# A change to a kernel

A Trainium2 kernel in raw Bass. Each change is traced through the code before it is run; then its result is given, and at the end why.

## The inputs

The reference program's inputs, by name, type and shape:

~~~text
L0_attn_x: float32 [8, 256, 128]
L0_attn_Wq: float32 [128, 128]
L0_attn_bq: float32 [128]
L0_attn_Wkd: float32 [128, 64]
L0_attn_bkd: float32 [64]
L0_attn_Wku: float32 [32, 256]
L0_attn_bku: float32 [256]
L0_attn_Wo: float32 [128, 128]
L0_attn_bo: float32 [128]
L0_ffn_shared_w1: float32 [512, 128]
L0_ffn_shared_b1: float32 [512]
L0_ffn_shared_w2: float32 [128, 512]
L0_ffn_shared_b2: float32 [128]
L0_ffn_router_w: float32 [8, 128]
L0_ffn_router_b: float32 [8]
L0_ffn_spec_w1: float32 [8, 512, 128]
L0_ffn_spec_b1: float32 [8, 512]
L0_ffn_spec_w2: float32 [8, 128, 512]
L0_ffn_spec_b2: float32 [8, 128]
L0_c: float32 [8, 128]
L0_wmod: float32 [128, 768]
L1_attn_alpha: float32 [1, 1, 128]
L1_attn_fc_w: float32 [128, 128]
L1_attn_fc_b: float32 [128]
L1_attn_fc_r_w: float32 [128, 128]
L1_attn_fc_r_b: float32 [128]
L1_attn_fc_i_w: float32 [128, 128]
L1_attn_fc_i_b: float32 [128]
L1_attn_fc_gate_w: float32 [128, 128]
L1_attn_fc_gate_b: float32 [128]
L1_attn_norm_w: float32 [128]
L1_attn_norm2_w: float32 [128]
L1_attn_mlp_gate_w: float32 [384, 128]
L1_attn_mlp_gate_b: float32 [384]
L1_attn_mlp_fc_w: float32 [384, 128]
L1_attn_mlp_fc_b: float32 [384]
L1_attn_out_w: float32 [128, 384]
L1_attn_out_b: float32 [128]
L1_ffn_Wg: float32 [128, 8]
L1_ffn_W1: float32 [8, 128, 256]
L1_ffn_W3: float32 [8, 128, 256]
L1_ffn_W2: float32 [8, 256, 128]
L1_c: float32 [8, 128]
L1_wmod: float32 [128, 768]
~~~

## The kernel

This version passes the check below. Parts that the changes do not touch are left out, as marked.

~~~python
import concourse.bass as bass
from concourse import mybir
from contextlib import ExitStack
TOK, D, BATCHES, SEQ = 2048, 128, 8, 256
BLK, NBLK = 512, 4
HEADS, HD, GROUPS = 16, 8, 4
UNITS = BATCHES * GROUPS
E0, F0 = 9, 512
E1, F1 = 8, 256
SCALE = HD ** -0.5
MASKED = -1e30
VECS = dict(bo=1, bq=4, bk=4, q_sign=1, q_keep=1, k_sign=1, k_keep=1, b1=4 * E0, pb=4, gb=3, fb=3,
            outb=1, alpha=1, norm=1, norm2=1, bkd=1, c=16, prio=8)
MATS = dict(wkd=64, wq=512, wo=512, router=8, wg=8, l1=4 * 128 + 3 * 384)
def columns(widths):
    at, out = 0, {}
    for name, width in widths.items():
        out[name] = at
        at += width
    return out, at
VAT, VN = columns(VECS)
MAT_AT, MN = columns(MATS)
def build(nc, xT, wmod, vecs, mats, kmats, rows, b2, w0, w1, comb0, comb1, outT):
    f32, r32, bf16 = mybir.dt.float32, mybir.dt.float32r, mybir.dt.bfloat16
    ALU, ACT, AX = mybir.AluOpType, mybir.ActivationFunctionType, mybir.AxisListType
    ctx = ExitStack()
    with ctx:
        def sb(name, shape, dt=f32):
            return ctx.enter_context(nc.sbuf_tensor(name, shape, dt))
        def sem(name):
            return ctx.enter_context(nc.semaphore(name))
        def f(ap):
            return ap.bitcast(f32)
        def blk(tile, t, n=BLK):
            return tile[:, t * n:(t + 1) * n]
        X = sb("X", [128, TOK])
        HN = sb("HN", [128, TOK])
        HH = sb("HH", [128, TOK], r32)
        HL = sb("HL", [128, TOK], r32)
        XC = sb("XC", [128, TOK])
        STAT = sb("STAT", [128, TOK])
        AR = sb("AR", [128, 17408])
        RA = sb("RA", [128, 8192], r32)
        WS = sb("WS", [128, 1024])
        WH = sb("WH", [128, 2, 1024], r32)
        WL = sb("WL", [128, 2, 1024], r32)
        V = sb("V", [128, VN])
        M = sb("M", [128, MN])
        LH = sb("LH", [128, MATS["l1"]], r32)
        LL = sb("LL", [128, MATS["l1"]], r32)
        KM = sb("KM", [64, 640])
        ROWS = sb("ROWS", [128, 136])
        B2 = sb("B2", [E0, 128])
        MOD = sb("MOD", [128, 2, 6, 8])
        MC = sb("MC", [128, 2, 2, 8])
        GS = sb("GS", [128, 2, 2, 8])
        GA = sb("GA", [128, 2, 2, 8])
        MG = sb("MG", [128, 2, 2, 8])
        BI = sb("BI", [128, 2, 4])
        SC = sb("SC", [128, 16])
        CON = sb("CON", [128, 4])
        OND = sb("OND", [128, 128])
        IDF = sb("IDF", [128, 128])
        IDB = sb("IDB", [128, 128], bf16)
        MQ = sb("MQ", [128, 256])
        MKK = sb("MKK", [128, 128], bf16)
        SP = sb("SP", [128, 4])
        PS = ctx.enter_context(nc.psum_tensor("PS", [128, 8, 512], f32))
        def vec(name, i=0):
            return V[:, VAT[name] + i:VAT[name] + i + 1]
        def mat(name, i=0, n=128):
            return M[:, MAT_AT[name] + i * n:MAT_AT[name] + (i + 1) * n]
        WMOD = AR[:, 0:1536]
        ON = AR[:, 0:8192].rearrange("p (g n) -> p g n", g=4)
        LAT = AR[0:64, 8192:10240]
        VALL = AR[:, 10240:12288].rearrange("p (i c) -> p i c", i=16)
        PR = AR[:, 12288:15360].rearrange("p (r j n) -> p r j n", r=2, j=4)
        VX = AR[:, 15360:17408].rearrange("p (b k n) -> p b k n", b=2, k=2)
        QKX = RA[:, 0:2048].rearrange("p (g k n) -> p g k n", g=4, k=2)
        QX, KX = QKX[:, :, 0, :], QKX[:, :, 1, :]
        QM = RA[:, 2048:2560].rearrange("p (r n) -> p r n", r=2)
        QKR = RA[:, 2560:3072].rearrange("p (k n) -> p k n", k=2)
        MASKED_S = STAT[:, 0:1024].rearrange("p (q j n) -> p q j n", q=2, j=2)
        QKT = sb("QKT", [128, 2, 256])
        KEPT = sb("KEPT", [128, 2, 4])
        SIGNED = sb("SIGNED", [128, 2, 4])
        NM = sb("NM", [128, 8])
        MP = sb("MP", [128, 2, 128], r32)
        OT = sb("OT", [128, 2, 256])
        SU = sb("SU", [128, 2, 256])
        G = AR[:, 0:2048].rearrange("p (c n) -> p c n", c=4)
        SG = AR[:, 2048:3072].rearrange("p (c n) -> p c n", c=2)
        YW = AR[:, 3072:4096].rearrange("p (r n) -> p r n", r=2)
        ACC = AR[:, 4096:6144]
        WB = AR[:, 6144:10240].rearrange("p (r n) -> p r n", r=2)
        CT = AR[:, 10240:12288]
        GH = RA[:, 0:4096].rearrange("p (r c n) -> p r c n", r=2, c=4)
        GL = RA[:, 4096:8192].rearrange("p (r c n) -> p r c n", r=2, c=4)
        R_, I_, GATE, HS, A_, SA = (AR[:, 2048 * i:2048 * (i + 1)] for i in range(6))
        H2 = AR[:, 12288:14336]
        GG = AR[:, 14336:15872].rearrange("p (c n) -> p c n", c=3)
        PF = AR[:, 15872:17408].rearrange("p (c n) -> p c n", c=3)
        RT = {n: AR[:, 12288 + 128 * i:12416 + 128 * i].rearrange("p (i e) -> p i e", e=8)
              for i, n in enumerate(("lg", "e", "k1", "k2", "e2", "w"))}
        RM = {n: sb("RM_" + n, [128, 16]) for n in ("m", "m1", "km1", "m2", "km2", "den")}
        COMB = sb("COMB", [128, 16, E0])
# ... lines 107 to 131 left out
        def moe_sems(n):
            names = ("logits", "lg", "exps", "rstep", "comb", "combT", "ct", "stored", "b2_psum", "acc_init",
                     "w_in", "split", "wb_in0", "wb_in1", "h", "act", "prod", "gh", "lo", "y", "ymul", "acc")
            return {k: sem(f"moe{n}_{k}") for k in names}
        moe = [moe_sems(0), moe_sems(1)]
        block = ctx.enter_context(nc.Block())
        def values_of(b0, kt, a, b):
            return VX[:, b0 % 2, kt, :].rearrange("p (h c) -> p h c", c=32)[:, :, a:b]
        def centred(k):
            return {0: 0, 1: 1, 2: 2, 5: 3}[k]
        turns = [(2, 0), (2, 1), (3, 0), (2, 2), (3, 1), (2, 3), (3, 2), (3, 3)]
        def norm_at(k, t):
            return 8 + turns.index((k, t)) if k in (2, 3) else 4 * k + t
        projected = [(p, t) for t in range(NBLK) for p in (0, 1, 3)] + [(2, t) for t in range(NBLK)]
        def evacuated(i):
            return sum(p != 3 for p, _ in projected[:i + 1])
        def variance_bank(k, t):
            return 6 + t % 2 if k == 4 else 4 + norm_at(k, t) % 2
        def split_at(k):
            return {1: 0, 3: 1, 4: 2, 5: 3}[k]
        @block.sync
        def _(sp):
# ... lines 154 to 160 left out
            sp.dma_start(B2[:, :], b2).then_inc(in_rows, 16)
            for n, (w, comb, ne, width) in enumerate(((w0, comb0, E0, 1024), (w1, comb1, E1, 768))):
                s = moe[n]
                for e in range(2):
                    if e == 1:
                        sp.wait_ge(s["split"], 2)
                    elif n == 1:
                        sp.wait_ge(moe[0]["split"], 2 * E0)
                    sp.dma_start(WS[:, 0:width], w[e, :, :]).then_inc(s["w_in"], 16)
                sp.wait_ge(s["ct"], 4)
                sp.dma_start(comb, CT[0:ne, :]).then_inc(s["stored"], 16)
                sp.wait_ge(s["stored"], 16)
                for e in range(2):
                    sp.dma_start(WB[:, e, :], comb[e:e + 1, :].to_broadcast([128, TOK])).then_inc(s[f"wb_in{e}"], 16)
                def later(e, slot):
                    sp.wait_ge(s["split"], 2 * e)
                    sp.dma_start(WS[:, 0:width], w[bass.ds(e, 1), :, :].rearrange("a p n -> p (a n)")).then_inc(s["w_in"], 16)
                    sp.wait_ge(s["ymul"], 4 * e - 4)
                    sp.dma_start(WB[:, slot, :], comb[bass.ds(e, 1), :].to_broadcast([128, TOK])).then_inc(s[f"wb_in{slot}"], 16)
                with sp.Fori(0, 3) as it:
                    for u in range(2):
                        later(2 * it + 2 + u, u)
                if ne == 9:
                    later(8, 0)
            for t in range(NBLK):
# ... lines 186 to 188 left out
        @block.gpsimd
        def _(gp):
            gp.memset(CON[:, 0:1], 1e-5).then_inc(const_done, 1)
            gp.memset(CON[:, 1:2], 1e-6).then_inc(const_done, 1)
            gp.memset(CON[:, 2:3], 1.0).then_inc(const_done, 1)
            gp.memset(OND[:, :], 1.0 / D).then_inc(const_done, 1)
            for m in (IDF, IDB, MQ, MKK, MP):
                gp.memset(f(m[:]) if m is MP else m[:], 0.0).then_inc(ident_done, 1)
            gp.wait_ge(ident_done, 5)
            for m in (IDF, IDB):
                gp.affine_select(out=m[:, :], in_=m[:, :], compare_op=ALU.not_equal, fill=1.0, base=0,
                                 pattern=[[-1, 128]], channel_multiplier=1).then_inc(ident_done, 1)
            gp.affine_select(out=MQ[:, 128:256], in_=MQ[:, 128:256], compare_op=ALU.is_ge, fill=MASKED, base=0,
                             pattern=[[-1, 128]], channel_multiplier=1).then_inc(ident_done, 1)
            gp.affine_select(out=MKK[:, :], in_=MKK[:, :], compare_op=ALU.is_ge, fill=MASKED, base=0,
                             pattern=[[1, 128]], channel_multiplier=-1).then_inc(ident_done, 1)
            for b0 in range(2):
                gp.memset(VX[:, b0, :, :], 0.0).then_inc(ones_done, 1)
            gp.wait_ge(ones_done, 2)
            for b0 in range(2):
                for kt in range(2):
                    gp.memset(values_of(b0, kt, 16, 24), 1.0).then_inc(ones_done, 1)
            gp.wait_ge(in_mats, 16)
            lm = M[:, MAT_AT["l1"]:MAT_AT["l1"] + MATS["l1"]]
            gp.tensor_scalar(LH[:, :], lm, 1.0, 0.0, ALU.mult, ALU.add).then_inc(l1_split, 1)
            gp.wait_ge(l1_split, 1)
            gp.tensor_tensor(out=LL[:, :], in0=lm, in1=f(LH[:, :]), op=ALU.subtract).then_inc(l1_split, 1)
            def split_weights(n, e, slot, width):
                s = moe[n]
                gp.tensor_scalar(WH[:, slot, 0:width], WS[:, 0:width], 1.0, 0.0, ALU.mult, ALU.add)\
                  .then_inc(s["split"], 1)
                gp.wait_ge(s["split"], 2 * e + 1)
                gp.tensor_tensor(out=WL[:, slot, 0:width], in0=WS[:, 0:width], in1=f(WH[:, slot, 0:width]),
                                 op=ALU.subtract).then_inc(s["split"], 1)
            def split_hidden(k, src, t):
                if k in (3, 4):
                    gp.wait_ge(nrm_done, norm_at(k, t) + 1)
                else:
                    gp.wait_ge(hn_done, 8 * centred(k) + 2 * t + 2)
                gp.tensor_scalar(blk(HH, t), blk(src, t), 1.0, 0.0, ALU.mult, ALU.add).then_inc(hh_done, 1)
            def experts(n, ne, width):
                s = moe[n]
                def acc(m, t, e=None):
                    gp.wait_ge(s["ymul"], m + 1)
                    if e is not None:
                        gp.wait_ge(s["w_in"], 16 * (e + 1))
                        gp.wait_ge(s["y"], m + 3)
                    if not isinstance(m, int) or m > 0:
                        gp.wait_ge(s["acc"], m)
                    gp.tensor_tensor(out=blk(ACC, t), in0=blk(ACC, t), in1=YW[:, t % 2, :], op=ALU.add)\
                      .then_inc(s["acc"], 1)
                gp.wait_ge(s["acc_init"], 4)
                for m in range(8):
                    acc(m, m % 4, 2 + m // 4 if m % 4 == 1 else None)
                    if m % 4 == 1:
                        split_weights(n, 2 + m // 4, m // 4, width)
                with gp.Fori(1, 3) as it:
                    for u in range(8):
                        acc(8 * it + u, u % 4, 2 * it + 2 + u // 4 if u % 4 == 1 else None)
                        if u % 4 == 1:
                            split_weights(n, 2 * it + 2 + u // 4, u // 4, width)
                for m in range(24, 4 * ne):
                    acc(m, m % 4, 8 if m == 25 and ne == 9 else None)
                    if m == 25 and ne == 9:
                        split_weights(n, 8, 0, width)
            def join(n):
                gp.wait_ge(qk_evac, 4 * n + 4)
                if n >= 4:
                    gp.wait_ge(st_done, 2 * n - 6)
                gp.tensor_tensor(out=QKX[:, n % 4, :, :], in0=QKT[:, :, :], in1=f(QKR), op=ALU.add)\
                  .then_inc(qx_ready, 2)
            for n in range(3):
                join(n)
            for n in range(UNITS):
                if n + 3 < UNITS:
                    join(n + 3)
            gp.wait_ge(moe[0]["w_in"], 16)
            split_weights(0, 0, 0, 1024)
            for t in range(NBLK):
                split_hidden(1, HN, t)
            for c in range(4):
                gp.wait_ge(moe[0]["act"], 2 * (c + 1))
                gp.tensor_tensor(out=GL[:, 0, c, :], in0=G[:, c, :], in1=f(GH[:, 0, c, :]), op=ALU.subtract)\
                  .then_inc(moe[0]["lo"], 1)
            gp.wait_ge(moe[0]["w_in"], 32)
            split_weights(0, 1, 1, 1024)
            experts(0, E0, 1024)
            gp.wait_ge(moe[0]["y"], 4 * E0)
            for e in range(2):
                gp.wait_ge(moe[1]["w_in"], 16 * (e + 1))
                split_weights(1, e, e, 768)
            for t in range(NBLK):
                split_hidden(3, XC, t)
            for t in range(NBLK):
                split_hidden(4, XC, t)
            for t in range(NBLK):
                for c in range(3):
                    i = 3 * t + c
                    gp.wait_ge(pf_done, i + 1)
                    if t >= 2:
                        gp.wait_ge(z_psum, t - 1)
                    gp.tensor_scalar(GH[:, t % 2, c, :], PF[:, c, :], 1.0, 0.0, ALU.mult, ALU.add)\
                      .then_inc(ph_done, 1)
            for t in range(NBLK):
                split_hidden(5, HN, t)
            gp.wait_ge(x_upd, 12)
            gp.memset(ACC, 0.0).then_inc(moe[1]["acc_init"], 4)
            experts(1, E1, 768)
        @block.scalar
        def _(act):
            def square(k, src, t):
                if k in (0, 1, 2, 5):
                    act.wait_ge(cen_done, 4 * centred(k) + t + 1)
                elif k == 3:
                    act.wait_ge(hn_done, 16 + 2 * t + 2)
                else:
                    act.wait_ge(hs2_done, t + 1)
                if k > 0:
                    act.wait_ge(nrm_done, norm_at(k - 1, t) + 1)
                act.activation(blk(STAT, t), blk(src, t), ACT.Square).then_inc(sq_done, 1)
            def inverse(k, t):
                eps = CON[:, 1:2] if k in (3, 4) else CON[:, 0:1]
                at = norm_at(k, t)
                act.wait_ge(var_done, at + 1)
                act.activation(blk(STAT, t), PS[:, variance_bank(k, t), :], ACT.Ln, bias=eps).then_inc(lnv_done, 1)
                act.wait_ge(lnv_done, at + 1)
                act.activation(blk(STAT, t), blk(STAT, t), ACT.Exp, scale=-0.5).then_inc(rstd_done, 1)
            def norm_stats(k, src):
                act.preload_act_table_set("natural_log_exp_and_others")
                for t in range(NBLK):
                    square(k, src, t)
                    if t > 0:
                        inverse(k, t - 1)
                inverse(k, NBLK - 1)
            def router_exp(n):
                s = moe[n]
                act.wait_ge(s["lg"], 3)
                act.activation(RT["e"][:, :, :], RT["lg"][:, :, :], ACT.Exp).then_inc(s["exps"], 1)
# ... lines 327 to 339 left out
            def evac_proj(n, g):
                if isinstance(n, int) and n == 0:
                    act.wait_ge(qk_bias, 4)
                act.wait_ge(proj_done, n + 1)
                if not (isinstance(n, int) and n == 0):
                    act.wait_ge(qx_ready, 2 * n)
                for i, name in enumerate(("q", "k")):
                    act.activation(QKT[:, i, :], PS[:, 6, 256 * i:256 * i + 256], ACT.Identity,
                                   bias=KEPT[:, i, g:g + 1], scale=vec(name + "_keep")).then_inc(qk_evac, 1)
                    act.activation(QKR[:, i, :], PS[:, 6, 256 * i:256 * i + 256], ACT.Identity,
                                   bias=SIGNED[:, i, g:g + 1], scale=vec(name + "_sign")).then_inc(qk_evac, 1)
            def exps(n, n0):
                for h in range(2):
                    act.wait_ge(st_done, 2 * n + h + 1)
                    if n0 >= 2:
                        act.wait_ge(pv_done, n - 1)
                    act.activation(PR[:, n0 % 2, 2 * h:2 * h + 2, :], PS[:, 2 + 2 * h:4 + 2 * h, 0:384],
                                   ACT.Exp, scale=SCALE).then_inc(exp_done, 1)
            def evac_out(n, n0):
                act.wait_ge(pv_done, n + 1)
                if n0 >= 2:
                    act.wait_ge(on_done, n - 1)
                act.activation(OT[:, n0 % 2, :], PS[:, 7, 0:256], ACT.Copy).then_inc(ot_done, 1)
            def recip(n, n0):
                act.wait_ge(su_done, n + 1)
                act.activation(SU[:, n0 % 2, :], SU[:, n0 % 2, :], ACT.Ln).then_inc(ls_done, 1)
                act.wait_ge(ls_done, n + 1)
                act.activation(SU[:, n0 % 2, :], SU[:, n0 % 2, :], ACT.Exp, scale=-1.0).then_inc(rsx_done, 1)
            def step(n0, it=0):
                n = n0 + 8 * it
                if n0 >= 2:
                    evac_out(n - 2, n0 - 2)
                exps(n, n0)
                if n0 + 3 < UNITS:
                    evac_proj(n + 3, (n0 + 3) % 4)
                if n0 >= 2:
                    recip(n - 2, n0 - 2)
# ... lines 377 to 380 left out
            for n in range(4):
                step(n)
            with act.Fori(0, 3) as it:
                for u in range(8):
                    step(4 + u, it)
# ... lines 386 to 401 left out
            def gelus(m, m0, e):
                for c in range(4):
# ... lines 404 to 406 left out
                    if m0 >= 2:
                        act.wait_ge(s["y"], m - 1)
                    if m0 % 4 == 0 and c == 0:
                        act.wait_ge(bias_done, e + 1)
                    bias = BI[:, m0 // 4 % 2, c:c + 1]
                    act.activation(G[:, c, :], PS[:, c, :], ACT.Gelu_apprx_tanh, bias=bias).then_inc(s["act"], 1)
                    act.activation(GH[:, m0 % 2, c, :], PS[:, c, :], ACT.Gelu_apprx_tanh, bias=bias)\
                       .then_inc(s["act"], 1)
                    if m0 % 4 == 3 and c == 0 and m0 < 35:
                        act.activation(BI[:, (m0 // 4 + 1) % 2, :], V[:, bass.ds(VAT["b1"] + 4 * e + 4, 4)],
                                       ACT.Copy).then_inc(bias_done, 1)
            act.activation(BI[:, 0, :], V[:, VAT["b1"]:VAT["b1"] + 4], ACT.Copy).then_inc(bias_done, 1)
            for m in range(8):
                gelus(m, m, m // 4)
            with act.Fori(1, 4) as it:
                for u in range(8):
                    gelus(8 * it + u, 8 + u, 2 * it + u // 4)
# ... lines 424 to 453 left out
            def root(t):
                act.wait_ge(sa_done, 2 * t + 2)
                act.activation(blk(SA, t), blk(SA, t), ACT.Ln).then_inc(ln_done, 1)
                act.wait_ge(ln_done, t + 1)
                act.activation(blk(SA, t), blk(SA, t), ACT.Exp, scale=0.5).then_inc(sqrt_done, 1)
# ... lines 459 to 486 left out
            router_exp(1)
            s1 = moe[1]
            def silus(m, m0):
                for c in range(2):
                    act.wait_ge(s1["h"], 2 * m + c + 1)
                    if m0 >= 1:
                        act.wait_ge(s1["prod"], 2 * m - 2 + c + 1)
                    act.activation(SG[:, c, :], PS[:, c, :], ACT.Silu).then_inc(s1["act"], 1)
                    act.wait_ge(s1["prod"], 2 * m + c + 1)
                    if m0 >= 2:
                        act.wait_ge(s1["y"], m - 1)
                    act.activation(GH[:, m0 % 2, c, :], G[:, c, :], ACT.Copy).then_inc(s1["gh"], 1)
            for m in range(8):
                silus(m, m)
            with act.Fori(1, 4) as it:
                for u in range(8):
                    silus(8 * it + u, 8 + u)
        @block.vector
        def _(dve):
            def centre(k, t):
                dve.wait_ge(mean_done, 4 * centred(k) + t + 1)
                dve.tensor_tensor(out=blk(XC, t), in0=blk(X, t), in1=PS[:, t, :], op=ALU.subtract)\
                   .then_inc(cen_done, 1)
            def normalise(k, t):
                layer, which = k // 2 if k < 5 else 1, {0: 0, 1: 1, 2: 0, 5: 1}[k]
                dve.wait_ge(rstd_done, norm_at(k, t) + 1)
                dve.tensor_tensor(out=blk(HN, t), in0=blk(XC, t), in1=blk(STAT, t), op=ALU.mult)\
                   .then_inc(nrm_done, 1)
                dve.wait_ge(nrm_done, norm_at(k, t) + 1)
                for b in (2 * t, 2 * t + 1):
                    dve.tensor_scalar(blk(HN, b, SEQ), blk(HN, b, SEQ), MC[:, layer, which, b:b + 1],
                                      MOD[:, layer, 3 * which, b:b + 1], ALU.mult, ALU.add)\
                       .then_inc(hn_done, 1)
            def rms(k, src, weight, t):
                dve.wait_ge(rstd_done, norm_at(k, t) + 1)
                dve.scalar_tensor_tensor(out=blk(XC, t), in0=blk(src, t), scalar=vec(weight),
                                         in1=blk(STAT, t), op0=ALU.mult, op1=ALU.mult)\
                   .then_inc(nrm_done, 1)
            def rest(k, src, t):
                dve.wait_ge(hh_done, 4 * split_at(k) + t + 1)
                dve.tensor_tensor(out=blk(HL, t), in0=blk(src, t), in1=f(blk(HH, t)), op=ALU.subtract)\
                   .then_inc(hl_done, 1)
            def residual_acc(n, s, ne, t):
                dve.wait_ge(s["acc"], 4 * ne - 3 + t)
                for b in (2 * t, 2 * t + 1):
                    ins = dve.scalar_tensor_tensor(out=blk(X, b, SEQ), in0=blk(ACC, b, SEQ),
                                                   scalar=MG[:, n, 1, b:b + 1], in1=blk(X, b, SEQ),
                                                   op0=ALU.mult, op1=ALU.add)
                ins.then_inc(x_upd, 1)
            def route(n, ne):
                s = moe[n]
                count = [0]
# ... lines 539 to 541 left out
                def each(x):
                    return x.unsqueeze(2).to_broadcast([128, 16, 8])
                def link(ins, name="rstep"):
                    count[0] += name == "rstep"
                    ins.then_inc(s[name], 1)
                    if name == "rstep":
                        dve.wait_ge(s[name], count[0])
                dve.wait_ge(s["logits"], 1)
                lp = PS[:, 7, 0:128].rearrange("p (i e) -> p i e", e=8)
                if n == 0:
                    rb = ROWS[:, 128:136].unsqueeze(1).to_broadcast([128, 16, 8])
                    dve.wait_ge(in_rows, 32)
                    dve.tensor_tensor(out=lg, in0=lp, in1=rb, op=ALU.add).then_inc(s["lg"], 1)
                else:
                    dve.tensor_copy(lg, lp).then_inc(s["lg"], 1)
                dve.wait_ge(s["lg"], 1)
                dve.tensor_reduce(m, lg, axis=AX.X, op=ALU.max).then_inc(s["lg"], 1)
                dve.wait_ge(s["lg"], 2)
                dve.tensor_tensor(out=lg, in0=lg, in1=each(m), op=ALU.subtract).then_inc(s["lg"], 1)
                dve.wait_ge(s["exps"], 1)
                link(dve.tensor_reduce(m1, e, axis=AX.X, op=ALU.max))
                link(dve.tensor_tensor(out=k1, in0=e, in1=each(m1), op=ALU.is_equal))
                link(dve.tensor_tensor(out=k1, in0=k1, in1=prio, op=ALU.mult))
                link(dve.tensor_reduce(km1, k1, axis=AX.X, op=ALU.max))
                link(dve.tensor_tensor(out=k1, in0=k1, in1=each(km1), op=ALU.is_equal))
                link(dve.scalar_tensor_tensor(out=e2, in0=k1, scalar=-2.0, in1=e, op0=ALU.mult, op1=ALU.add))
                link(dve.tensor_reduce(m2, e2, axis=AX.X, op=ALU.max))
                link(dve.tensor_tensor(out=k2, in0=e2, in1=each(m2), op=ALU.is_equal))
                link(dve.tensor_tensor(out=k2, in0=k2, in1=prio, op=ALU.mult))
                link(dve.tensor_reduce(km2, k2, axis=AX.X, op=ALU.max))
                link(dve.tensor_tensor(out=k2, in0=k2, in1=each(km2), op=ALU.is_equal))
                link(dve.tensor_tensor(out=k1, in0=k1, in1=k2, op=ALU.add))
                link(dve.tensor_tensor(out=w, in0=k1, in1=e, op=ALU.mult))
                link(dve.tensor_tensor(out=den, in0=m1, in1=m2, op=ALU.add))
                link(dve.reciprocal(den, den))
                dve.tensor_tensor(out=COMB[:, :, 0:8], in0=w, in1=each(den), op=ALU.mult).then_inc(s["comb"], 1)
                if ne == 9:
                    dve.memset(COMB[:, :, 8:9], 1.0).then_inc(s["comb"], 1)
            def routes_in(n, ne):
                s = moe[n]
                for t in range(NBLK):
                    dve.wait_ge(s["combT"], t + 1)
                    dve.tensor_copy(CT[0:ne, t * BLK:(t + 1) * BLK], PS[0:ne, 6 + t % 2, :]).then_inc(s["ct"], 1)
            def moe_scale(s, m, m0, pair):
                slot = m0 // 4 % 2
                dve.wait_ge(s["y"], m + 1)
                dve.wait_ge(s[f"wb_in{slot}"], 16 * (pair + 1))
                if m0 >= 2:
                    dve.wait_ge(s["acc"], m - 1)
                t = m0 % 4
                dve.tensor_tensor(out=YW[:, m0 % 2, :], in0=PS[:, 4 + m0 % 4, :],
                                  in1=WB[:, slot, t * BLK:(t + 1) * BLK], op=ALU.mult).then_inc(s["ymul"], 1)
            dve.wait_ge(in_vec, 16)
            for t in range(NBLK):
                centre(0, t)
            dve.wait_ge(mod_psum, 1)
            mp = PS[:, 7, 0:96].rearrange("p (l i b) -> p l i b", l=2, i=6)
            dve.tensor_copy(MOD[:, :, :, :], mp).then_inc(mod_done, 1)
            dve.tensor_scalar(MC[:, :, :, :], mp[:, :, 1::3, :], 1.0, None, ALU.add).then_inc(mod_done, 1)
            dve.wait_ge(mod_done, 2)
            gates = MOD[:, :, 2::3, :]
            dve.tensor_scalar(GS[:, :, :, :], gates, 0.0, 2.0, ALU.is_ge, ALU.mult).then_inc(gate_done, 1)
            for layer in range(2):
                dve.scalar_tensor_tensor(out=GA[:, layer, :, :], in0=gates[:, layer, :, :], scalar=-1.0,
                                         in1=gates[:, layer, :, :], op0=ALU.mult, op1=ALU.max)\
                   .then_inc(gate_done, 1)
            dve.wait_ge(gate_done, 3)
            dve.tensor_scalar(GA[:, :, :, :], GA[:, :, :, :], 0.25, None, ALU.max).then_inc(gate_done, 1)
            dve.wait_ge(gate_done, 4)
            dve.scalar_tensor_tensor(out=MG[:, :, :, :].rearrange("p l w b -> p (l w b)"),
                                     in0=GS[:, :, :, :].rearrange("p l w b -> p (l w b)"), scalar=-1.0,
                                     in1=GA[:, :, :, :].rearrange("p l w b -> p (l w b)"),
                                     op0=ALU.add, op1=ALU.mult).then_inc(gate_done, 1)
            for t in range(NBLK):
                normalise(0, t)
            def all_values(j):
                dve.wait_ge(v_psum, j + 1)
                dve.tensor_tensor(out=VALL[:, 4 * j:4 * j + 4, :],
                                  in0=PS[:, 2 + j, :].rearrange("p (i c) -> p i c", i=4),
                                  in1=ROWS[:, 0:128].unsqueeze(1).to_broadcast([128, 4, 128]), op=ALU.add)\
                   .then_inc(vall_done, 1)
            nmv = NM[:, :].rearrange("p (q j) -> p q j", q=2)
            def maxima(n, n0, h):
                dve.wait_ge(s_done, 2 * n + h + 1)
                if h == 0 and n0 >= 1:
                    dve.wait_ge(mp_ready, 2 * n)
                for q, (first, width) in enumerate(((0, 128), (128, 256))):
                    for j in range(2):
                        mm = dve.tensor_tensor_reduce(
                            out=MASKED_S[:, q, j, 0:width], in0=PS[:, j, first:first + width], in1=MQ[:, 256 - width:256],
                            scale=-1.0, scalar=-MASKED, op0=ALU.add, op1=ALU.min,
                            accum_out=NM[:, 4 * q + 2 * h + j:4 * q + 2 * h + j + 1])
                    mm.then_inc(max_done, 1)
            def spread_max(n, n0):
                dve.wait_ge(max_done, 4 * n + 4)
                if n0 >= 1:
                    dve.wait_ge(mt_done, n)
                dve.tensor_copy(MP[:, :, 24::32], nmv).then_inc(mp_ready, 1)
                dve.wait_ge(mp_ready, 2 * n + 1)
                dve.tensor_tensor(out=f(MP[:, :, 25::32]), in0=nmv, in1=f(MP[:, :, 24::32]),
                                  op=ALU.subtract).then_inc(mp_ready, 1)
            def with_max(n, n0):
                dve.wait_ge(mt_done, n + 1)
                if n0 >= 2:
                    dve.wait_ge(st_done, 2 * n - 2)
                dve.tensor_tensor(out=QM[:, n0 % 2, :], in0=f(QX[:, n0 % 4, :]), in1=PS[:, 7, 256:512], op=ALU.add)\
                   .then_inc(qm_ready, 1)
            def spread_sum(n, n0):
                if n0 == 0:
                    dve.wait_ge(ot_done, n + 1)
                dve.stream_shuffle(SU[:, n0 % 2, :], OT[:, n0 % 2, :], [16] * 32).then_inc(su_done, 1)
            def divide(n, n0, it):
                dve.wait_ge(rsx_done, n + 1)
                if n0 + 1 < UNITS:
                    dve.wait_ge(ot_done, n + 2)
                if n0 >= 1:
                    dve.wait_ge(on_done, n)
                dve.tensor_tensor(out=ON[:, n0 % 4, bass.ds((2 * it + n0 // 4) * SEQ, SEQ)],
                                  in0=OT[:, n0 % 2, :], in1=SU[:, n0 % 2, :], op=ALU.mult).then_inc(on_done, 1)
            def place_values(b, b0):
                for kt in range(2):
                    own = VALL[:, bass.ds(2 * b + kt, 1), :].rearrange("p a (h c) -> p (a h) c", c=8)
                    dve.tensor_copy(values_of(b0, kt, 0, 8), own).then_inc(vx_ready, 1)
            def attended(t):
                dve.wait_ge(wo_done, t + 1)
                for b in (2 * t, 2 * t + 1):
                    dve.tensor_scalar(blk(XC, b, SEQ), PS[:, 6, (b % 2) * SEQ:(b % 2 + 1) * SEQ], vec("bo"),
                                      MG[:, 0, 0, b:b + 1], ALU.add, ALU.mult).then_inc(y_scaled, 1)
                dve.wait_ge(y_scaled, 2 * t + 2)
                dve.tensor_tensor(out=blk(X, t), in0=blk(X, t), in1=blk(XC, t), op=ALU.add).then_inc(x_upd, 1)
            def step(n0, it=0):
                n = n0 + 8 * it
# ... lines 674 to 678 left out
                if n0 >= 2:
                    spread_sum(n - 2, n0 - 2)
                if n0 % 4 == 0 and n0 > 0:
                    place_values(2 * it + n0 // 4, n0 // 4)
                if n0 + 1 < UNITS:
# ... lines 684 to 688 left out
            for i, name in enumerate(("q", "k")):
                bias = V[:, VAT["b" + name]:VAT["b" + name] + 4]
                dve.tensor_scalar(KEPT[:, i, :], bias, vec(name + "_keep"), None, ALU.mult).then_inc(qk_bias, 1)
                dve.tensor_scalar(SIGNED[:, i, :], bias, vec(name + "_sign"), None, ALU.mult).then_inc(qk_bias, 1)
            dve.wait_ge(sp_done, 3)
            dve.scalar_tensor_tensor(out=SP[:, 3:4], in0=vec("alpha"), scalar=0.0, in1=SP[:, 2:3],
                                     op0=ALU.max, op1=ALU.add).then_inc(sp_done, 1)
            dve.wait_ge(sp_done, 4)
            dve.tensor_scalar(SP[:, 3:4], SP[:, 3:4], -8.0, None, ALU.mult).then_inc(sp_done, 1)
            dve.wait_ge(ident_done, 9)
            dve.wait_ge(in_rows, 32)
# ... lines 700 to 736 left out
            def bias_sum(t):
                dve.wait_ge(s["b2_psum"], t + 1)
                dve.tensor_copy(blk(ACC, t), PS[:, 6 + t % 2, :]).then_inc(s["acc_init"], 1)
            def lower0(m, m0):
                for c in range(4):
                    dve.wait_ge(s["act"], 2 * (4 * m + c + 1))
                    if m0 >= 2:
                        dve.wait_ge(s["y"], m - 1)
                    dve.tensor_tensor(out=GL[:, m0 % 2, c, :], in0=G[:, c, :], in1=f(GH[:, m0 % 2, c, :]),
                                      op=ALU.subtract).then_inc(s["lo"], 1)
# ... lines 747 to 751 left out
            for m in range(2, 8):
                lower0(m + 1, m + 1)
                moe_scale(s, m - 2, m - 2, 0)
            with dve.Fori(1, 4) as it:
                for u in range(8):
                    lower0(8 * it + u + 1, 9 + u)
# ... lines 758 to 787 left out
            for t in range(NBLK):
# ... lines 789 to 791 left out
                dve.scalar_tensor_tensor(out=blk(HS, t), in0=PS[:, i % 8, :], scalar=vec("pb", 3),
                                         in1=blk(I_, t), op0=ALU.add, op1=ALU.mult).then_inc(hsi_done, 1)
            def one_less_square(t):
                dve.wait_ge(a_done, t + 1)
                dve.scalar_tensor_tensor(out=blk(SA, t), in0=blk(A_, t), scalar=-1.0, in1=blk(A_, t),
                                         op0=ALU.mult, op1=ALU.mult).then_inc(sa_done, 1)
                dve.wait_ge(sa_done, 2 * t + 1)
                dve.tensor_scalar(blk(SA, t), blk(SA, t), 1.0, 1e-37, ALU.add, ALU.max).then_inc(sa_done, 1)
            def recurrence(t):
                dve.wait_ge(hsi_done, t + 1)
# ... lines 802 to 804 left out
                for b in (2 * t, 2 * t + 1):
                    dve.tensor_tensor_scan(out=blk(I_, b, SEQ), data0=blk(A_, b, SEQ), data1=blk(HS, b, SEQ),
                                           initial=0.0, op0=ALU.mult, op1=ALU.add).then_inc(scan_done, 1)
                dve.wait_ge(scan_done, 2 * t + 2)
                dve.wait_ge(p1_done, 8 + t + 1)
                dve.tensor_tensor(out=blk(H2, t), in0=blk(I_, t), in1=blk(GATE, t), op=ALU.mult).then_inc(hs2_mul, 1)
                dve.wait_ge(hs2_mul, t + 1)
                dve.tensor_tensor(out=blk(H2, t), in0=blk(H2, t), in1=blk(HN, t), op=ALU.add).then_inc(hs2_done, 1)
            one_less_square(0)
            one_less_square(1)
# ... lines 815 to 828 left out
            def mlp_mid(t):
                for c in range(3):
# ... lines 831 to 834 left out
                    dve.scalar_tensor_tensor(out=PF[:, c, :], in0=PS[:, 3 + c, :], scalar=vec("fb", c),
                                             in1=GG[:, c, :], op0=ALU.add, op1=ALU.mult).then_inc(pf_done, 1)
                for c in range(3):
                    i = 3 * t + c
# ... lines 839 to 841 left out
            def mlp_out(t):
                dve.wait_ge(z_psum, t + 1)
                dve.scalar_tensor_tensor(out=blk(XC, t), in0=PS[:, 6 + t % 2, :], scalar=vec("outb"),
                                         in1=blk(H2, t), op0=ALU.add, op1=ALU.add).then_inc(z_done, 1)
                dve.wait_ge(z_done, t + 1)
                for b in (2 * t, 2 * t + 1):
                    ins = dve.scalar_tensor_tensor(out=blk(X, b, SEQ), in0=blk(XC, b, SEQ),
                                                   scalar=MG[:, 1, 0, b:b + 1], in1=blk(X, b, SEQ),
                                                   op0=ALU.mult, op1=ALU.add)
                ins.then_inc(x_upd, 1)
            mlp_mid(0)
            for t in range(3):
                mlp_mid(t + 1)
                mlp_out(t)
            centre(5, 0)
            centre(5, 1)
            mlp_out(3)
            centre(5, 2)
            normalise(5, 0)
            centre(5, 3)
            normalise(5, 1)
            rest(5, HN, 0)
            normalise(5, 2)
            rest(5, HN, 1)
            normalise(5, 3)
            rest(5, HN, 2)
            rest(5, HN, 3)
            route(1, E1)
            routes_in(1, E1)
            s1 = moe[1]
            def middle1(m, m0, meanwhile=None):
                for c in range(2):
                    dve.wait_ge(s1["act"], 2 * m + c + 1)
                    if m0 >= 1:
                        dve.wait_ge(s1["lo"], 2 * m - 2 + c + 1)
                    dve.tensor_tensor(out=G[:, c, :], in0=PS[:, 2 + c, :], in1=SG[:, c, :], op=ALU.mult)\
                       .then_inc(s1["prod"], 1)
                    if c == 1 and meanwhile:
                        meanwhile()
                    dve.wait_ge(s1["gh"], 2 * m + c + 1)
                    if m0 >= 2:
                        dve.wait_ge(s1["y"], m - 1)
                    dve.tensor_tensor(out=GL[:, m0 % 2, c, :], in0=G[:, c, :], in1=f(GH[:, m0 % 2, c, :]),
                                      op=ALU.subtract).then_inc(s1["lo"], 1)
            for m in range(3):
                middle1(m, m)
            for m in range(2, 8):
                middle1(m + 1, m + 1, lambda: moe_scale(s1, m - 2, m - 2, 0))
            with dve.Fori(1, 3) as it:
                for u in range(8):
                    middle1(8 * it + u + 1, 9 + u,
                            lambda: moe_scale(s1, 8 * it + u - 2, 6 + u, it - (u < 2)))
            for m in range(24, 31):
                middle1(m + 1, m + 1, lambda: moe_scale(s1, m - 2, m - 2, (m - 2) // 8))
            for m in (29, 30, 31):
                moe_scale(s1, m, m, 3)
            for t in range(NBLK):
                residual_acc(1, s1, E1, t)
        @block.tensor
        def _(pe):
            def three(out, wh, wl, xh, xl, first, last):
                pe.matmul(out, wh, xh, start=first, stop=False)
                pe.matmul(out, wl, xh, start=False, stop=False)
                return pe.matmul(out, wh, xl, start=False, stop=last)
            def mean(k, t):
                if k == 0:
                    pe.wait_ge(in_x[t], 16)
                else:
                    pe.wait_ge(x_upd, 4 * centred(k) + t - 3)
                if k == 1 and t == 0:
                    pe.wait_ge(max_done, 4 * UNITS)
                elif k == 1 and t == 2:
                    pe.wait_ge(exp_done, 2 * UNITS - 1)
                pe.matmul(PS[:, t, :], OND[:, :], blk(X, t), start=True, stop=True).then_inc(mean_done, 1)
            def variance(k, t):
                at = norm_at(k, t)
                pe.wait_ge(sq_done, at + 1)
                if k == 1 and t == 0:
                    pe.wait_ge(exp_done, 2 * UNITS)
                if at >= 2:
                    pe.wait_ge(lnv_done, at - 1)
                pe.matmul(PS[:, variance_bank(k, t), :], OND[:, :], blk(STAT, t), start=True, stop=True)\
                  .then_inc(var_done, 1)
            def router(n, t):
                name = ("router", "wg")[n]
                pe.wait_ge(hn_done, 8 * centred((1, 5)[n]) + 2 * t + 2)
                for i in range(4 * t, 4 * t + 4):
                    mm = pe.matmul(PS[:, 7, 8 * i:8 * i + 8], HN[:, 128 * i:128 * i + 128], mat(name, 0, 8),
                                   start=True, stop=True)
                if t == 3:
                    mm.then_inc(moe[n]["logits"], 1)
            def route_out(n, ne, t):
                s = moe[n]
                if t == 0:
                    pe.wait_ge(s["comb"], 2 if ne == 9 else 1)
                if t >= 2:
                    pe.wait_ge(s["ct"], t - 1)
                for i in range(4 * t, 4 * t + 4):
                    mm = pe.transpose(PS[0:ne, 6 + t % 2, 128 * (i % 4):128 * (i % 4) + 128], COMB[:, i, 0:ne],
                                      IDF[:, :])
                mm.then_inc(s["combT"], 1)
# ... lines 943 to 964 left out
            def project(n, n0, it):
                g, cols = n0 % 4, bass.ds((2 * it + n0 // 4) * SEQ, SEQ)
                if n0 >= 1:
                    pe.wait_ge(qk_evac, 4 * n)
                pe.matmul(PS[:, 6, 0:256], mat("wq", g), HN[:, cols], start=True, stop=True)
                pe.matmul(PS[:, 6, 256:512], KM[:, 128 * g:128 * g + 128], LAT[:, cols], start=True, stop=True)\
                  .then_inc(proj_done, 1)
            def diagonal(bank):
                return PS[:, bank, :].rearrange("p (a b) -> p a b", b=256)[:, :, 0:128]
            def mask(m):
                return m[:, :].unsqueeze(1).to_broadcast([128, 2, 128])
            def scores(n, n0, h):
                g = n0 % 4
                if h == 0:
                    pe.wait_ge(qx_ready, 2 * n + 2)
                    if n0 >= 1:
                        pe.wait_ge(max_done, 4 * n)
                else:
                    pe.wait_ge(max_done, 4 * n + 2)
                for j in range(2):
# ... lines 985 to 1018 left out
            def out_proj(t):
                pe.wait_ge(on_done, 8 * t + 8)
                if t == 0:
                    pe.wait_ge(qk_evac, 4 * UNITS)
                else:
                    pe.wait_ge(y_scaled, 2 * t)
                for g in range(4):
                    mm = pe.matmul(PS[:, 6, :], mat("wo", g), ON[:, g, t * BLK:(t + 1) * BLK],
                                   start=(g == 0), stop=(g == 3))
                mm.then_inc(wo_done, 1)
            def maxima_t(n, n0):
                pe.wait_ge(mp_ready, 2 * n + 2)
                if n0 >= 3:
                    pe.wait_ge(ot_done, n - 2)
                for q in range(2):
                    mm = pe.transpose(PS[:, 7, 256 + 128 * q:384 + 128 * q], f(MP[:, q, :]), IDF[:, :])
                mm.then_inc(mt_done, 1)
            def step(n0, it=0):
# ... lines 1037 to 1041 left out
                if n0 + 3 < UNITS:
                    project(n + 3, n0 + 3, it)
                else:
                    out_proj(n0 - 29)
                if n0 + 1 < UNITS:
# ... lines 1047 to 1051 left out
            def keep_clock(count, bank=7):
                for _ in range(count):
                    pe.matmul(PS[:, bank, :], LH[:, 0:128], LH[:, 0:512], start=True, stop=True)
# ... lines 1055 to 1079 left out
            for n in range(1, 4):
                step(n)
            with pe.Fori(0, 3) as it:
                for u in range(8):
                    step(4 + u, it)
# ... lines 1085 to 1102 left out
            def bias_out(t):
                pe.wait_ge(s["ct"], 4)
                if t >= 2:
                    pe.wait_ge(s["acc_init"], t - 1)
                pe.matmul(PS[:, 6 + t % 2, :], B2[:, :], CT[0:E0, t * BLK:(t + 1) * BLK], start=True, stop=True)\
                  .then_inc(s["b2_psum"], 1)
            def hidden0(m, m0, c):
                slot, t = m0 // 4 % 2, m0 % 4
                w = slice(128 * c, 128 * c + 128)
                if m0 >= 1:
                    pe.wait_ge(s["act"], 2 * (4 * m - 3 + c))
                three(PS[:, c, :], WH[:, slot, w], WL[:, slot, w], blk(HH, t), blk(HL, t), True, True)\
                    .then_inc(s["h"], 1)
            def output0(m, m0, c):
                slot = m0 // 4 % 2
                w = slice(512 + 128 * c, 640 + 128 * c)
                pe.wait_ge(s["lo"], 4 * m + c + 1)
                if c == 0 and m0 >= 4:
                    pe.wait_ge(s["ymul"], m - 3)
                elif c == 0 and m0 >= 2:
                    pe.wait_ge(s["acc_init"], 1 + m0)
                mm = three(PS[:, 4 + m0 % 4, :], WH[:, slot, w], WL[:, slot, w], GH[:, m0 % 2, c, :],
                           GL[:, m0 % 2, c, :], c == 0, c == 3)
                if c == 3:
                    mm.then_inc(s["y"], 1)
            def step0(m, m0, e_next, ahead=True, between=None):
                if ahead and m0 % 4 == 3:
                    pe.wait_ge(s["split"], 2 * e_next + 2)
                for c in range(4):
                    if ahead:
                        hidden0(m + 1, m0 + 1, c)
                    output0(m, m0, c)
                    if between:
                        between(c)
            def routes_between(c):
                if c == 1 or c == 2:
                    route_out(0, E0, 2 * c - 2)
                    route_out(0, E0, 2 * c - 1)
            def biases_between(c):
                bias_out(c)
# ... lines 1143 to 1148 left out
            for m in range(2, 8):
                step0(m, m, m // 4 + 1)
            with pe.Fori(1, 4) as it:
                for u in range(8):
                    step0(8 * it + u, 8 + u, 2 * it + u // 4 + 1)
            for m in range(32, 35):
                step0(m, m, 8)
            def between_last(c):
                if c == 1:
                    mean(2, 0)
                elif c == 2:
                    mean(2, 1)
# ... lines 1161 to 1166 left out
            def projections(first, end):
                for i in range(first, end):
                    p, t = projected[i]
                    w = slice(128 * p, 128 * p + 128)
                    pe.wait_ge(hl_done, 4 + t + 1)
                    if i >= 8:
                        pe.wait_ge(p1_done, evacuated(i - 8))
                        if projected[i - 8][0] == 3:
                            pe.wait_ge(hsi_done, projected[i - 8][1] + 1)
                    three(PS[:, i % 8, :], LH[:, w], LL[:, w], blk(HH, t), blk(HL, t), True, True)\
                        .then_inc(p1_psum, 1)
# ... lines 1178 to 1189 left out
            def mlp_hidden(t):
                for c in range(3):
                    i = 3 * t + c
                    pe.wait_ge(hl_done, 8 + t + 1)
                    if t >= 1:
                        pe.wait_ge(pf_done, i - 2)
                    for which in range(2):
                        w = slice(512 + 384 * which + 128 * c, 640 + 384 * which + 128 * c)
                        mm = three(PS[:, 3 * which + c, :], LH[:, w], LL[:, w], blk(HH, t), blk(HL, t), True, True)
                    mm.then_inc(mlp_psum, 1)
                    if t == 0 and c == 0:
                        variance(4, 3)
            def mlp_output(t):
                if t >= 2:
                    pe.wait_ge(z_done, t - 1)
                else:
                    pe.wait_ge(lnv_done, 20)
                for c in range(3):
                    pe.wait_ge(pl_done, 3 * t + c + 1)
                    w = slice(1280 + 128 * c, 1408 + 128 * c)
                    mm = three(PS[:, 6 + t % 2, :], LH[:, w], LL[:, w], GH[:, t % 2, c, :], GL[:, t % 2, c, :],
                               c == 0, c == 2)
                mm.then_inc(z_psum, 1)
# ... lines 1213 to 1229 left out
            router(1, 3)
            s1 = moe[1]
            def hidden1(m, m0, c):
                slot, t = m0 // 4 % 2, m0 % 4
                if m0 >= 1:
                    pe.wait_ge(s1["act"], 2 * m - 1 + c)
                    pe.wait_ge(s1["prod"], 2 * m - 1 + c)
                for which in range(2):
                    w = slice(256 * which + 128 * c, 256 * which + 128 * c + 128)
                    mm = three(PS[:, 2 * which + c, :], WH[:, slot, w], WL[:, slot, w], blk(HH, t), blk(HL, t),
                               True, True)
                mm.then_inc(s1["h"], 1)
            def output1(m, m0, c):
                slot = m0 // 4 % 2
                w = slice(512 + 128 * c, 640 + 128 * c)
                pe.wait_ge(s1["lo"], 2 * m + c + 1)
                if c == 0 and m0 >= 4:
                    pe.wait_ge(s1["ymul"], m - 3)
                elif c == 0 and m0 >= 2:
                    pe.wait_ge(s1["ct"], 1 + m0)
                mm = three(PS[:, 4 + m0 % 4, :], WH[:, slot, w], WL[:, slot, w], GH[:, m0 % 2, c, :],
                           GL[:, m0 % 2, c, :], c == 0, c == 1)
                if c == 1:
                    mm.then_inc(s1["y"], 1)
            def step1(m, m0, e_next, ahead=True):
                if ahead and m0 % 4 == 3:
                    pe.wait_ge(s1["split"], 2 * e_next + 2)
                for c in range(2):
                    if ahead:
                        hidden1(m + 1, m0 + 1, c)
                    output1(m, m0, c)
            pe.wait_ge(hl_done, 16)
            pe.wait_ge(s1["split"], 2)
            for c in range(2):
                hidden1(0, 0, c)
            for t in range(NBLK):
                route_out(1, E1, t)
            for m in range(8):
                step1(m, m, m // 4 + 1)
            with pe.Fori(1, 3) as it:
                for u in range(8):
                    step1(8 * it + u, 8 + u, 2 * it + u // 4 + 1)
            for m in range(24, 32):
                step1(m, m, m // 4 + 1, ahead=m < 31)
def layouts(inputs):
# ... lines 1275 to 1277 left out
    def heads(v, parts):
        v = v.reshape(v.shape[:-1] + (4, 4, 1, 8))
        out = np.zeros(v.shape[:-2] + (4, 8), f4)
        out[..., :parts, :] = v
        return out.reshape(out.shape[:-4] + (4, 128))
    vecs = np.zeros((128, VN), f4)
    def put(name, v):
        v = v.reshape(v.shape[0], -1)
        vecs[:v.shape[0], VAT[name]:VAT[name] + v.shape[1]] = v
# ... lines 1287 to 1308 left out
    put("prio", np.tile(np.arange(8, 0, -1, dtype=f4), (128, 1)))
# ... lines 1310 to 1324 left out
    return dict(
# ... lines 1326 to 1330 left out
        rows=np.tile(rows, (128, 1)),
# ... lines 1332 to 1335 left out
def kernel(**inputs):
# ... lines 1337 to 1341 left out
    for name, value in layouts(inputs).items():
        value = np.ascontiguousarray(value)
        arrays[f"in_{name}"] = value
        args.append(nc.dram_tensor(f"in_{name}", value.shape, mybir.dt.from_np(value.dtype),
                                   kind="ExternalInput").ap())
    for n, ne in enumerate((E0, E1)):
        args.append(nc.dram_tensor(f"comb_{n}", (ne, TOK), mybir.dt.float32, kind="Internal").ap())
    args.append(nc.dram_tensor("out_xT", (D, TOK), mybir.dt.float32, kind="ExternalOutput").ap())
# ... lines 1350 to 1353 left out
~~~

## The check

Each version is built for the chip and then run in the instruction-level simulator with its race detector on. The run must end, and the outputs must be finite and agree with the reference within bounds. A version can fail by a data race, a semaphore race, a deadlock, NaN or inf, wrong values, a read of memory that it has not written, or a refusal by the build. The simulator fills memory that was never written with NaN and refuses most reads of bytes that still belong to an earlier tile.

## Change 1, to the kernel above

~~~diff
--- before.py
+++ after.py
@@ -228,29 +228,12 @@
                 gp.tensor_scalar(blk(HH, t), blk(src, t), 1.0, 0.0, ALU.mult, ALU.add).then_inc(hh_done, 1)
             def experts(n, ne, width):
                 s = moe[n]
-                def acc(m, t, e=None):
-                    gp.wait_ge(s["ymul"], m + 1)
-                    if e is not None:
-                        gp.wait_ge(s["w_in"], 16 * (e + 1))
-                        gp.wait_ge(s["y"], m + 3)
-                    if not isinstance(m, int) or m > 0:
-                        gp.wait_ge(s["acc"], m)
-                    gp.tensor_tensor(out=blk(ACC, t), in0=blk(ACC, t), in1=YW[:, t % 2, :], op=ALU.add)\
-                      .then_inc(s["acc"], 1)
-                gp.wait_ge(s["acc_init"], 4)
-                for m in range(8):
-                    acc(m, m % 4, 2 + m // 4 if m % 4 == 1 else None)
-                    if m % 4 == 1:
-                        split_weights(n, 2 + m // 4, m // 4, width)
-                with gp.Fori(1, 3) as it:
-                    for u in range(8):
-                        acc(8 * it + u, u % 4, 2 * it + 2 + u // 4 if u % 4 == 1 else None)
-                        if u % 4 == 1:
-                            split_weights(n, 2 * it + 2 + u // 4, u // 4, width)
-                for m in range(24, 4 * ne):
-                    acc(m, m % 4, 8 if m == 25 and ne == 9 else None)
-                    if m == 25 and ne == 9:
-                        split_weights(n, 8, 0, width)
+                def split_after(m, e, slot):
+                    gp.wait_ge(s["w_in"], 16 * (e + 1))
+                    gp.wait_ge(s["y"], m + 3)
+                    split_weights(n, e, slot, width)
+                for e in range(2, ne):
+                    split_after(4 * e - 7, e, e % 2)
             def join(n):
                 gp.wait_ge(qk_evac, 4 * n + 4)
                 if n >= 4:
@@ -591,6 +574,9 @@
                 t = m0 % 4
                 dve.tensor_tensor(out=YW[:, m0 % 2, :], in0=PS[:, 4 + m0 % 4, :],
                                   in1=WB[:, slot, t * BLK:(t + 1) * BLK], op=ALU.mult).then_inc(s["ymul"], 1)
+                dve.wait_ge(s["ymul"], m + 1)
+                dve.tensor_tensor(out=blk(ACC, t), in0=blk(ACC, t), in1=YW[:, m0 % 2, :], op=ALU.add)\
+                   .then_inc(s["acc"], 1)
             dve.wait_ge(in_vec, 16)
             for t in range(NBLK):
                 centre(0, t)
@@ -883,6 +869,7 @@
                         dve.wait_ge(s1["y"], m - 1)
                     dve.tensor_tensor(out=GL[:, m0 % 2, c, :], in0=G[:, c, :], in1=f(GH[:, m0 % 2, c, :]),
                                       op=ALU.subtract).then_inc(s1["lo"], 1)
+            dve.wait_ge(s1["acc_init"], 4)
             for m in range(3):
                 middle1(m, m)
             for m in range(2, 8):
~~~

### Trace

1. Hunks.
- Hunk 1 (gpsimd `experts`): removes `acc` with its `ymul`, `acc` and `acc_init` waits and its `ACC` add. `split_after` now loops over `e`, touching `w_in`, `y`, `split`, `WS`, `WH`, `WL`.
- Hunk 2 (vector `moe_scale`): after the `YW` write, adds `wait_ge(s["ymul"], m + 1)` and an `ACC` add that increments `acc`.
- Hunk 3 (vector, layer 1): adds `dve.wait_ge(s1["acc_init"], 4)` before the first `middle1`.

2. Hunk 1, thresholds. The call is `split_after(4 * e - 7, e, e % 2)`.
- e=2: m=1, `w_in` ≥ 48, `y` ≥ 4, slot 0. The old code at m=1 passed e=2, slot 0, `y` ≥ 4.
- e=3: m=5, `w_in` ≥ 64, `y` ≥ 8, slot 1. The old m=5 gave the same.
- e=5: m=13, `y` ≥ 16, slot 1. The old it=1, u=5 gave expert 5, slot 1, m+3=16.
- e=8 (n=0): m=25, `y` ≥ 28, slot 0, as in the old tail. With ne=8 the loop ends at e=7: m=21, `y` ≥ 24, slot 1.

3. Can `WH`/`WL` be overwritten while TensorE reads them, now that `ymul` and `acc` no longer hold gpsimd? The slot for e was last read by expert e-2, whose last step is 4e-5. Its `output0` raises `y` to 4e-4, which is exactly m+3. The Trainium skill's TensorE page states that matmuls complete in program order, so that `y` value covers the hidden matmuls before it too. In `WS`, the load for e waits on `split` ≥ 2e, and `w_in` ≥ 16(e+1) precedes the split. The pair inside `split_weights` is linked by `split` ≥ 2e+1.

4. Is there a cycle among sync, gpsimd and vector? `later(e, slot)` loads `WS`, then waits on `ymul` ≥ 4e-4 before `WB`. The split of expert 3 needs `w_in` 64, so sync must pass expert 2's `ymul` ≥ 4. That comes from `moe_scale` 0..3, which need `y` 1..4 and `wb_in0` from expert 0. TensorE's expert-1 weights were split before `experts`, so none of that needs expert 3. For e=8, sync must first pass `ymul` ≥ 24, or steps 0..23 of experts 0..5. The split of expert 5 needs only `ymul` ≥ 12. The chain always steps backward.

5. Hunk 2, the `YW` hazard. Step m writes slot m0%2, and `ymul` becomes m+1. The added wait asks for m+1 before the add reads `YW`: 1 for m=0, 15 for m=14, 36 for m=35. Only vector increments `ymul`, once per step, so no later increment can stand in. Reuse: step m overwrites what add m-2 read, and `acc` ≥ m-1 says that adds 0..m-2 finished. For m=2 that is `acc` ≥ 1, add 0. The m0 < 2 steps have fresh slots within a layer. Layer 1 step 0 comes after `residual_acc(0, ..., 3)`, whose `acc` ≥ 36 drained the last layer-0 add; its `mlp_out` increments, up to `x_upd` 12, also precede.

6. The read-modify-write of `ACC`. Add m touches block m%4, last touched by add m-4. `acc` ≥ m-1 covers it: m=4 asks for 3 and needs 1. In the layer-1 loop at it=1, u=0, m=6 and m0=6: `acc` ≥ 5, add 2 included.

7. Layer 0 loses gpsimd's `acc_init` ≥ 4, and vector gets no explicit wait there. Is the first add ordered after `bias_sum`'s `tensor_copy(blk(ACC, t), ...)`? The VectorE page warns that queue order alone does not make a same-engine read after a write safe, so another chain is needed. The printed loop runs `lower0(3, 3)` and then `moe_scale(s, 0, 0, 0)`. `lower0(3, 3)` waits on `act` up to 32, so on the gelu of the step-3 hidden matmuls. In `step0(2, ...)`, `hidden0(3, 3, 1)` is issued after `output0(2, 2, 0)`, which waits on `acc_init` ≥ 3. Hence before adds 0 and 1 the first three copies have landed, and they cover blocks 0 and 1.

8. Block 2 is already covered by that value 3. For block 3, add 3 follows `lower0(6, 6)`, whose hidden matmuls follow `output0(3, 3, 0)` with `acc_init` ≥ 4. The gelu's `h` wait is in the partly omitted `gelus`, but the act-to-h link is a hazard the change leaves alone; further, `lower0(6, 6)` itself waits on `y` ≥ 5, which alone implies output 3 and `acc_init` 4. `lower0(3, 3)` gives `y` ≥ 2, and `lower0(4, 4)` before add 1 gives `y` ≥ 3, implying `acc_init` ≥ 3. For add 0 on `y` alone, `biases_between` inside step 1 would be needed, and that call is unseen; the `act` route does not need it.

9. Layer 1: gpsimd's `gp.memset(ACC, 0.0).then_inc(..., 4)` waits on `x_upd` ≥ 12, and vector raises that at `mlp_out(3)`, before the new wait in program order. Gpsimd's earlier `split_hidden(5, HN, t)` needs `hn_done`, from `normalise(5, t)`, also earlier. The route and `ct` work precedes the wait as well. So the wait is met, and all layer-1 adds follow the memset.

10. Does gpsimd running ahead after layer 0 touch live data? `gp.wait_ge(moe[0]["y"], 4 * E0)` still precedes the layer-1 weight splits and the `HH` rewrites, so layer-0 matmuls have finished. `ACC` is not written before `x_upd` 12, which follows every `residual_acc` of layer 0.

11. End of each layer: `residual_acc` waits on `acc` ≥ 4ne-3+t: 33 to 36, or 29 to 32. Each value is raised by the add of step 4(ne-1)+t, inside a `moe_scale` that always had to precede it for `ymul`. Lines 758 to 787 are unseen, but moving the add into `moe_scale` asks for no new predecessor. `mean(2, 0)` at `x_upd` ≥ 5 depends on step 32 as before.

12. Legality: the new add has three fp32 SBUF operands of [128, 512], all starting at partition 0, so the two-input quadrant hang does not arise. The last add of `moe_scale` and the following `lower0` or `middle1` write different regions (`ACC` 4096:6144; `GL` in `RA`; `G` 0:2048). No allocation changes.

13. Weighing: no fault was found. The riskiest new access is layer 0's first `ACC` add against vector's own `bias_sum` copies. It is closed by `pe.wait_ge(s["acc_init"], 1 + m0)` carried through `act` into `lower0(3, 3)`. The forecast is a pass, with some doubt left by the unseen parts of the layer-0 start and tail.

Verdict before the run: it passes the check (chance of passing: 88 in 100).

### Result

The version passed the check. It also gave the right result on a Trainium2 chip.

## Why change 1 passed

A near version failed with a data race:

~~~text
RaceCondition: Single-core race (core 0)
READ(AR) without proper synchronization with prior op WRITE(AR) which is Pool instruction #113, but this READ is only synchronized with Pool instructions through #112.
Prior Instruction I-440 :  PL Memset out=[dt.float32@AR_set+4096:[[17408, 128], [1, 2048]]] mode=Const constant=0  update:S[moe1_acc_init]+=4
Current Instruction I-3807 : DVE TensorTensor wait:S[moe1_ymul]>=1 out=[dt.float32@AR_set+4096:[[17408, 128], [1, 512]]] in=[dt.float32@AR_set+4096:[[17408, 128], [1, 512]], dt.float32@AR_set+3072:[[17408, 128], [1, 512]]] op=AluOpType.add  update:S[moe1_acc]++1
~~~

From that version to this one:

~~~diff
--- before.py
+++ after.py
@@ -870,4 +870,5 @@
                     dve.tensor_tensor(out=GL[:, m0 % 2, c, :], in0=G[:, c, :], in1=f(GH[:, m0 % 2, c, :]),
                                       op=ALU.subtract).then_inc(s1["lo"], 1)
+            dve.wait_ge(s1["acc_init"], 4)
             for m in range(3):
                 middle1(m, m)
~~~

The place most easily broken is layer 1's first `ACC` add, now on the vector engine. `ACC` is zeroed by another engine: `gp.memset(ACC, 0.0).then_inc(moe[1]["acc_init"], 4)`. In the passing kernel, gpsimd did both the memset and the adds, and `gp.wait_ge(s["acc_init"], 4)` in `experts` stood between them. The change removes that wait with the adds.

The near version has no replacement. Its message pairs I-440, the Pool memset (#113), with I-3807, the vector add, which waits only for `S[moe1_ymul]>=1` and is ordered with Pool only through #112. Before layer 1's first `ACC` add nothing else carries the memset's completion: `output1` waits on `ct`, not `acc_init`. `dve.wait_ge(s1["acc_init"], 4)` before the first `middle1` orders every layer-1 add after it. It cannot deadlock, since the `x_upd` 12 and `hn_done` values gpsimd needs are raised earlier in vector order.

Layer 0 needs no such line: `pe.wait_ge(s["acc_init"], 1 + m0)` demands 3 and then 4, and reaches vector through `y` and `act`. Inside `moe_scale`, `dve.wait_ge(s["ymul"], m + 1)` orders the `YW` read.

The deciding rule is in the overview page: engines run in parallel and only a semaphore orders them.

The trace in hindsight. Step 9 decided it, tying the new wait to the memset and showing that the wait is met. 

Step 13 ranked layer 0's first add as riskiest; the near run shows the exposed pair was layer 1's memset and add, which step 9 had closed. Step 4 is incomplete: `moe_scale` 23 follows `lower0(26, ...)`, so it also needs expert 6's split, whose load needs `ymul` ≥ 16; the chain still steps backward.

Step 7's `act` route rests on the left-out `h` wait in `gelus`, and step 11 on left-out tail lines; the passing run settles both for the checker, and the chip result was right too.

To carry over. When an accumulation moves to another engine, find each initialiser of the accumulator, per layer, and check that its completion semaphore reaches the new engine, directly or through a chain such as layer 0's, because the old engine's wait leaves with the removed code.
